# A change to a kernel

A Trainium2 kernel in Tile. Each change is traced through the code before it is run; then its result is given, and at the end why.

## The inputs

From the reference program:

~~~python
kernel_name = 'mk_macaron_d1_jaxref_r8_ac37a9'
_drawn_inputs = setup_inputs
def setup_inputs(seed: int=0):
    np.random.seed(seed)
    _w = jnp.asarray
    def _L0_attn_setup():
        import jax, jax.numpy as jnp
        import numpy as np
        D_MODEL = 128
        NUM_HEADS = 16
        D_K = D_MODEL // NUM_HEADS
        BATCH, SEQ = (2, 256)
        key = jax.random.key(seed)
        k = jax.random.split(key, 5)
        std = np.sqrt(2.0 / (D_MODEL + D_MODEL)).astype(np.float32)
        return {'x': jax.random.normal(k[0], (BATCH, SEQ, D_MODEL), dtype=jnp.float32), 'WQ': jax.random.normal(k[1], (D_MODEL, D_MODEL), dtype=jnp.float32) * std, 'WK': jax.random.normal(k[2], (D_MODEL, D_MODEL), dtype=jnp.float32) * std, 'WV': jax.random.normal(k[3], (D_MODEL, D_MODEL), dtype=jnp.float32) * std, 'WO': jax.random.normal(k[4], (D_MODEL, D_MODEL), dtype=jnp.float32) * std}
    _L0_attn_in = _L0_attn_setup()
    def _L0_ffn_setup():
        import jax, jax.numpy as jnp
        import numpy as np
        B, T, D, H, E, TOPK = (2, 256, 128, 256, 8, 2)
        key = jax.random.key(seed)
        ks = jax.random.split(key, 5)
        s_in = 1.0 / np.sqrt(D)
        s_hid = 1.0 / np.sqrt(H)
        return {'x': jax.random.normal(ks[0], (B, T, D), dtype=jnp.float32), 'gate_w': jax.random.normal(ks[1], (E, D), dtype=jnp.float32) * s_in, 'w1': jax.random.normal(ks[2], (E, H, D), dtype=jnp.float32) * s_in, 'w2': jax.random.normal(ks[3], (E, D, H), dtype=jnp.float32) * s_hid, 'w3': jax.random.normal(ks[4], (E, H, D), dtype=jnp.float32) * s_in}
    _L0_ffn_in = _L0_ffn_setup()
    _d = {'L0_attn_x': _L0_attn_in['x'], 'L0_attn_WQ': _L0_attn_in['WQ'], 'L0_attn_WK': _L0_attn_in['WK'], 'L0_attn_WV': _L0_attn_in['WV'], 'L0_attn_WO': _L0_attn_in['WO'], 'L0_ffn_gate_w': _L0_ffn_in['gate_w'], 'L0_ffn_w1': _L0_ffn_in['w1'], 'L0_ffn_w2': _L0_ffn_in['w2'], 'L0_ffn_w3': _L0_ffn_in['w3']}
    _x0 = _d['L0_attn_x']
    _d['L0_attn_x'] = jax.random.normal(jax.random.fold_in(jax.random.key(seed), 1), (16, 256, 128), dtype=_x0.dtype)
    del _x0
    return _d
def setup_inputs(seed=0):
    import zlib
    import numpy as np
    out = dict(_drawn_inputs(seed))
    spreads = {}
    factors = {}
    for name, (base, spread) in spreads.items():
        noise = np.random.default_rng([zlib.crc32(name.encode()), seed]).standard_normal(out[name].shape)
        drawn = base * np.exp(spread * noise) if base else spread * noise
        out[name] = jnp.asarray(drawn.astype(out[name].dtype))
    for name, factor in factors.items():
        out[name] = (out[name] * factor).astype(out[name].dtype)
    return out
~~~

## The kernel

This version passes the check below.

~~~python
import itertools
from contextlib import ExitStack
import concourse.bass as bass
import concourse.tile as tile
from concourse import mybir
from concourse.bass import ts
from concourse.masks import make_identity
from concourse._compat import with_exitstack
FP = mybir.dt.float32
BF = mybir.dt.bfloat16
I32 = mybir.dt.int32
AF = mybir.ActivationFunctionType
ALU = mybir.AluOpType
AX = mybir.AxisListType
PSUM = bass.MemoryType.PSUM
P = 128
NB, SEQ, D = 16, 256, 128
NH, DK = 16, 8
NE, NHID = 8, 256
NHC = NHID // P
NG = NH // 4
BLK = 512
NBLK = NB * SEQ // BLK
TPB = BLK // P
NT = NB * SEQ // P
EPS = 1e-5
NHALF = 2
HBLK = NBLK // NHALF
HT = NT // NHALF
JG = 3
NJG = 13
NJ = JG * NJG
MASKED = -1e30
@with_exitstack
def macaron_kernel(
    ctx: ExitStack,
    tc: tile.TileContext,
    x: bass.AP,
    wq: bass.AP,
    wk: bass.AP,
    wv: bass.AP,
    wo: bass.AP,
    gate_w: bass.AP,
    w1: bass.AP,
    w3: bass.AP,
    w2: bass.AP,
    out: bass.AP,
):
    nc = tc.nc
    const = ctx.enter_context(tc.tile_pool(name="const", bufs=1))
    xpool = ctx.enter_context(tc.tile_pool(name="xpool", bufs=1))
    tpool = ctx.enter_context(tc.tile_pool(name="tpool", bufs=2))
    work = ctx.enter_context(tc.tile_pool(name="work", bufs=2))
    small = ctx.enter_context(tc.tile_pool(name="small", bufs=3))
    xs = []
    for t in range(NBLK):
        xs.append(xpool.tile([P, TPB, D], FP, tag=f"x{t}", name=f"x{t}"))
    def load_x(h):
        for t in range(h * HBLK, (h + 1) * HBLK):
            nc.sync.dma_start(
                out=xs[t], in_=x[ts(t, BLK), :].rearrange("(c p) d -> p c d", p=P)
            )
    sorted_x = [tc.dram_tile([NJ * P, D], FP, name=f"sorted_x{h}") for h in range(NHALF)]
    sorted_y = [tc.dram_tile([NJ * P, D], FP, name=f"sorted_y{h}") for h in range(NHALF)]
    zeros = const.tile([P, NJG * D], FP)
    nc.vector.memset(zeros, 0.0)
    def clear(h):
        rows = sorted_x[h].rearrange("(p c) d -> p (c d)", p=P)
        for n in range(JG):
            nc.sync.dma_start(out=rows[:, ts(n, NJG * D)], in_=zeros)
    gw_sb = const.tile([D, NE], FP)
    nc.scalar.dma_start(out=gw_sb, in_=gate_w)
    load_x(0)
    clear(0)
    load_x(1)
    w13_sb = const.tile([D, NE, 2, NHID], FP)
    w2_sb = const.tile([P, NHC, NE, D], FP)
    w13_f = w13_sb.rearrange("d e w h -> d (e w h)")
    w2_f = w2_sb.rearrange("p c e d -> p (c e d)")
    for n, w in enumerate((w1, w3)):
        nc.sync.dma_start(out=w13_sb[:, :, n, :], in_=w.rearrange("d (e h) -> d e h", h=NHID))
    nc.sync.dma_start(out=w2_sb, in_=w2)
    clear(1)
    wq_sb = const.tile([D, NG, P], FP)
    wk_sb = const.tile([D, NG, P], FP)
    wv_sb = const.tile([D, D], FP)
    wo_sb = const.tile([D, D], FP)
    nc.sync.dma_start(out=wq_sb.rearrange("d g c -> d (g c)"), in_=wq)
    nc.sync.dma_start(out=wk_sb.rearrange("d g c -> d (g c)"), in_=wk)
    nc.sync.dma_start(out=wv_sb, in_=wv)
    nc.sync.dma_start(out=wo_sb, in_=wo)
    ident = const.tile([P, P], FP)
    make_identity(nc, ident)
    ident_b = const.tile([P, P], BF)
    nc.vector.tensor_copy(ident_b, ident)
    mask_f = const.tile([P, P], FP)
    nc.gpsimd.memset(mask_f, 0.0)
    nc.gpsimd.affine_select(
        out=mask_f,
        in_=mask_f,
        compare_op=ALU.is_ge,
        fill=MASKED,
        base=0,
        pattern=[[-1, P]],
        channel_multiplier=1,
    )
    mask_two = const.tile([P, 2, P], BF)
    for i in range(2):
        nc.vector.tensor_copy(mask_two[:, i, :], mask_f)
    mask_qk = mask_two.rearrange("p i c -> p (i c)")
    k_bias = const.tile([P, 1], FP)
    nc.vector.tensor_reduce(k_bias, ident[:, DK::32], AX.X, ALU.add, negate=True)
    neg_half = const.tile([P, TPB], FP)
    nc.gpsimd.memset(neg_half, -0.5)
    rank = const.tile([P, HT, NE], FP)
    for e in range(NE):
        nc.gpsimd.memset(rank[:, :, e], float(NE - e))
    ones_b = const.tile([P, P], BF)
    nc.vector.memset(ones_b, 1.0)
    before_f = const.tile([P, P], FP)
    nc.gpsimd.memset(before_f, 1.0)
    nc.gpsimd.affine_select(
        out=before_f,
        in_=before_f,
        compare_op=ALU.is_gt,
        fill=0.0,
        base=0,
        pattern=[[1, P]],
        channel_multiplier=-1,
    )
    before_b = const.tile([P, P], BF)
    nc.vector.tensor_copy(before_b, before_f)
    zero8 = const.tile([P, NE], FP)
    nc.vector.memset(zero8, 0.0)
    scans = []
    for i in range(2):
        sc = const.tile([P, NE + HT, NE], FP, tag=f"scan{i}", name=f"scan{i}")
        nc.vector.memset(sc, 0.0)
        scans.append(sc)
    jgrid_i = const.tile([1, NJG * 4, NE], I32)
    nc.gpsimd.iota(
        jgrid_i, pattern=[[JG, NJG], [1, 4], [0, NE]], base=0, channel_multiplier=0
    )
    jgrid = const.tile([1, NJG * 4, NE], FP)
    nc.vector.tensor_copy(jgrid, jgrid_i)
    logits = const.tile([P, NT, NE], FP)
    def moments(t):
        xt = xs[t]
        st = small.tile([P, TPB, 6], FP, tag="bnst", name="st")
        mv = small.tile([P, TPB, 2], FP, tag="bnmv", name="mv")
        for c in range(TPB):
            nc.vector.bn_stats(st[:, c, :], xt[:, c, :])
            nc.vector.bn_aggr(mv[:, c, :], st[:, c, :])
        ve = small.tile([P, TPB], FP, tag="ve", name="ve")
        nc.vector.tensor_scalar(ve, mv[:, :, 1], EPS, None, ALU.add)
        rstd = small.tile([P, TPB], FP, tag="rstd", name="rstd")
        nc.gpsimd.tensor_tensor(rstd, ve, neg_half, ALU.pow)
        return mv, rstd
    def normed_by(t, mv, rstd):
        xn = xpool.tile([P, TPB, D], FP, tag=f"xn{t}", name=f"xn{t}")
        for c in range(TPB):
            nc.vector.tensor_scalar(
                xn[:, c, :],
                xs[t][:, c, :],
                mv[:, c, 0:1],
                rstd[:, c : c + 1],
                ALU.subtract,
                ALU.mult,
            )
        return xn
    def norm(t):
        return normed_by(t, *moments(t))
    def transposed(t, xn, ps):
        pt = ps.tile([P, BLK], FP, tag="misc", name="pt")
        for c in range(TPB):
            nc.tensor.transpose(pt[:, ts(c, P)], xn[:, c, :], ident)
        xnT = tpool.tile([D, BLK], FP, tag=f"xnT{t % 2}", name=f"xnT{t}")
        nc.scalar.copy(xnT, pt)
        return xnT
    def gate_logits(t, xnT, ps):
        pl = ps.tile([P, TPB, NE], FP, tag="misc", name="pl")
        for c in range(TPB):
            nc.tensor.matmul(
                out=pl[:, c, :], lhsT=xnT[:, ts(c, P)], rhs=gw_sb, start=True, stop=True
            )
        nc.vector.tensor_copy(logits[:, ts(t, TPB), :], pl)
    def route(h, ps):
        full = [P, HT, NE]
        lg = logits[:, ts(h, HT), :]
        def new(name, shape=full, dt=FP, bufs=2):
            return work.tile(shape, dt, tag=f"g_{name}", name=name, bufs=bufs)
        def over(v):
            return v.unsqueeze(2).to_broadcast(full)
        def first_max(v, n):
            m = new(f"m{n}", [P, HT])
            nc.vector.tensor_reduce(m, v, AX.X, ALU.max)
            r = new(f"r{n}")
            nc.vector.tensor_tensor(r, v, over(m), ALU.is_equal)
            nc.vector.tensor_tensor(r, r, rank, ALU.mult)
            rm = new(f"rm{n}", [P, HT])
            nc.vector.tensor_reduce(rm, r, AX.X, ALU.max)
            hot = new(f"hot{n}")
            nc.vector.tensor_tensor(hot, r, over(rm), ALU.is_equal)
            return m, hot
        m1, hot1 = first_max(lg, 1)
        rest = new("rest")
        nc.vector.scalar_tensor_tensor(rest, hot1, -3.0e38, lg, ALU.mult, ALU.add)
        m2, hot2 = first_max(rest, 2)
        both = new("both", full, BF)
        nc.vector.tensor_tensor(both, hot1, hot2, ALU.add)
        bf = both.rearrange("p t e -> p (t e)")
        pc = ps.tile([P, HT, NE], FP, tag="misc", name="pc")
        nc.tensor.matmul(
            out=pc.rearrange("p t e -> p (t e)"), lhsT=ones_b, rhs=bf, start=True, stop=True
        )
        pos = ps.tile([P, HT, NE], FP, tag="misc", name="pos")
        nc.tensor.matmul(
            out=pos.rearrange("p t e -> p (t e)"), lhsT=before_b, rhs=bf, start=True, stop=True
        )
        src = scans[0]
        nc.vector.tensor_copy(src[:, NE:, :], pc)
        for n in range(4):
            dst = scans[(n + 1) % 2]
            s = 1 << n
            nc.vector.tensor_tensor(
                dst[:, NE:, :], src[:, NE:, :], src[:, NE - s : NE - s + HT, :], ALU.add
            )
            src = dst
        count = src[:, NE + HT - 1, :]
        ci = new("ci", [P, NE], I32)
        nc.vector.tensor_scalar(ci, count, float(P - 1), None, ALU.add)
        nc.vector.tensor_scalar(ci, ci, 7, None, ALU.arith_shift_right)
        nt = new("nt", [P, NE])
        nc.vector.tensor_copy(nt, ci)
        upto = new("upto", [P, NE])
        nc.vector.tensor_tensor_scan(upto, nt, zero8, 0.0, ALU.add, ALU.add)
        base = new("base", [P, NE])
        nc.vector.tensor_tensor(base, upto, nt, ALU.subtract)
        row = new("row")
        nc.vector.scalar_tensor_tensor(
            row,
            base.unsqueeze(1).to_broadcast(full),
            float(P),
            src[:, NE - 1 : NE - 1 + HT, :],
            ALU.mult,
            ALU.add,
        )
        nc.vector.tensor_tensor(row, row, pos, ALU.add)
        rows = new("rows", [P, 2, HT])
        pick = new("pick")
        for n, hot in enumerate((hot1, hot2)):
            nc.vector.tensor_tensor(pick, hot, row, ALU.mult)
            nc.vector.tensor_reduce(rows[:, n, :], pick, AX.X, ALU.add)
        rowi = new("rowi", [P, 2, HT], I32)
        nc.vector.tensor_copy(rowi, rows)
        past = new("past", [1, NJG * 4, NE])
        nc.vector.tensor_tensor(
            past, jgrid, upto[0:1, :].unsqueeze(1).to_broadcast([1, NJG * 4, NE]), ALU.is_ge
        )
        ej = new("ej", [1, NJG * 4])
        nc.vector.tensor_reduce(ej, past, AX.X, ALU.add)
        eji = new("eji", [1, NJG * 4], I32)
        nc.vector.tensor_scalar(eji, ej, float(NE - 1), None, ALU.min)
        d = new("d", [P, HT])
        nc.vector.tensor_tensor(d, m2, m1, ALU.subtract)
        ex = new("ex", [P, HT])
        nc.scalar.activation(ex, d, AF.Exp)
        den = new("den", [P, HT])
        nc.vector.tensor_scalar(den, ex, 2.0, 2.0, ALU.mult, ALU.add)
        c = new("c", [P, 2, HT])
        nc.vector.reciprocal(c[:, 0, :], den)
        nc.vector.tensor_tensor(c[:, 1, :], ex, c[:, 0, :], ALU.mult)
        return rowi, eji, c
    def scatter(h, xns, rowi):
        key = f"scatter{h}{groups[h]}"
        groups[h] += 1
        for t in range(HT):
            for n in range(2):
                i = nc.gpsimd.indirect_dma_start(
                    out=sorted_x[h],
                    out_offset=bass.IndirectOffsetOnAxis(ap=rowi[:, n, t : t + 1], axis=0),
                    in_=xns[t // TPB][:, t % TPB, :],
                    in_offset=None,
                )
                apart(i, key)
                yield
    groups = [0] * NHALF
    def apart(i, key):
        tc.declare_no_dep(i.ins, group=key, reason="rows of their own")
        tc.add_to_no_dep_group(key, i.ins)
    def experts(h, eji, ps_x, ps_h, ps_t, ps_y):
        loaded, xTs, hs, gs, gTs, es = {}, {}, {}, {}, {}, {}
        ys = {}
        def load(g):
            xg = work.tile([P, JG, D], FP, tag="xg", name="xg", bufs=3)
            nc.sync.dma_start(
                out=xg, in_=sorted_x[h][ts(g, JG * P), :].rearrange("(c p) d -> p c d", p=P)
            )
            loaded[g] = xg
        def turn(g):
            px = ps_x.tile([P, JG, P], FP, tag="x", name="px")
            xg = loaded.pop(g)
            for c in range(JG):
                nc.tensor.transpose(px[:, c, :], xg[:, c, :], ident)
            xT = work.tile([D, JG, P], FP, tag="xgT", name="xgT", bufs=2)
            nc.scalar.copy(xT, px)
            xTs[g] = xT
            _, es[g] = nc.values_load_multi_w_load_instructions(
                eji[0:1, 4 * g : 4 * g + JG],
                engines=[mybir.EngineType.PE],
                min_val=0,
                max_val=NE - 1,
                skip_runtime_bounds_check_because="the values are held within the experts",
            )
        def hidden(j):
            g, c = divmod(j, JG)
            ph = ps_h.tile([P, 2, NHID], FP, tag="h", name="ph")
            nc.tensor.matmul(
                out=ph.rearrange("p w h -> p (w h)"),
                lhsT=xTs[g][:, c, :],
                rhs=w13_f[:, bass.ds(es[g][c] * (2 * NHID), 2 * NHID)],
                start=True,
                stop=True,
            )
            gt = work.tile([P, NHID], FP, tag="gt", name="gt", bufs=3)
            nc.scalar.activation(gt, ph[:, 0, :], AF.Silu)
            nc.vector.tensor_tensor(gt, gt, ph[:, 1, :], ALU.mult)
            gs[j] = gt
        def flip(j):
            pt = ps_t.tile([P, NHC, P], FP, tag="t", name="pgt")
            gt = gs.pop(j)
            for hc in range(NHC):
                nc.tensor.transpose(pt[:, hc, :], gt[:, ts(hc, P)], ident)
            gT = work.tile([P, NHC, P], FP, tag="gT", name="gT", bufs=3)
            nc.vector.tensor_copy(gT, pt)
            gTs[j] = gT
            return gT
        def project(j):
            g, c = divmod(j, JG)
            if c == 0:
                ys[g] = ps_y.tile([P, JG, D], FP, tag="y", name="py")
            gT = gTs.pop(j)
            for hc in range(NHC):
                nc.tensor.matmul(
                    out=ys[g][:, c, :],
                    lhsT=gT[:, hc, :],
                    rhs=w2_f[:, bass.ds(es[g][c] * D + hc * (NE * D), D)],
                    start=(hc == 0),
                    stop=(hc == NHC - 1),
                )
            if c == JG - 1:
                yg = work.tile([P, JG, D], FP, tag="yg", name="yg", bufs=3)
                nc.scalar.copy(yg, ys.pop(g))
                nc.sync.dma_start(
                    out=sorted_y[h][ts(g, JG * P), :].rearrange("(c p) d -> p c d", p=P), in_=yg
                )
        load(0)
        load(1)
        turn(0)
        for j in range(NJ + 2):
            if j < NJ:
                hidden(j)
                if j % JG == 0:
                    g = j // JG
                    if g + 2 < NJG:
                        load(g + 2)
                    if g + 1 < NJG:
                        turn(g + 1)
            gT = flip(j - 1) if 0 <= j - 1 < NJ else None
            if 0 <= j - 2:
                project(j - 2)
            yield gT
    def combine(h, rowi, c, after_block):
        late = []
        def add():
            t, n, yt = late.pop(0)
            b, k = divmod(t, TPB)
            xt = xs[h * HBLK + b]
            nc.vector.scalar_tensor_tensor(
                xt[:, k, :], yt, c[:, n, t : t + 1], xt[:, k, :], ALU.mult, ALU.add
            )
            if k == TPB - 1 and n == 1:
                after_block(h * HBLK + b)
        for t in range(HT):
            for n in range(2):
                yt = work.tile([P, D], FP, tag="yt", name="yt", bufs=8)
                nc.gpsimd.indirect_dma_start(
                    out=yt,
                    out_offset=None,
                    in_=sorted_y[h],
                    in_offset=bass.IndirectOffsetOnAxis(ap=rowi[:, n, t : t + 1], axis=0),
                )
                late.append((t, n, yt))
                if len(late) > 4:
                    add()
                yield
        while late:
            add()
    tick = const.tile([P, 1], FP)
    def step_after(result, transfers):
        nc.gpsimd.tensor_copy(tick, result)
        next(transfers, None)
    def ffn(routes, beside, between=lambda: None):
        with (
            tc.tile_pool(name="ps_x", bufs=2, space=PSUM) as ps_x,
            tc.tile_pool(name="ps_h", bufs=2, space=PSUM) as ps_h,
            tc.tile_pool(name="ps_t", bufs=2, space=PSUM) as ps_t,
            tc.tile_pool(name="ps_y", bufs=2, space=PSUM) as ps_y,
        ):
            for h, (_, eji, _) in enumerate(routes):
                with tc.manual_schedule(engines={mybir.EngineType.PE, mybir.EngineType.Pool}):
                    for j, gT in enumerate(experts(h, eji, ps_x, ps_h, ps_t, ps_y)):
                        if gT is not None:
                            step_after(gT[:, 0, 0:1], beside[h])
                        if h == 0 and j == 4:
                            between()
                for _ in beside[h]:
                    pass
    def attention(transfers):
        with (
            tc.tile_pool(name="ps_s", bufs=1, space=PSUM) as ps_s,
            tc.tile_pool(name="ps_o", bufs=1, space=PSUM) as ps_o,
            tc.tile_pool(name="ps_m", bufs=3, space=PSUM) as ps_m,
        ):
            NP = NH // 2
            normed, xns, routes = {}, [], []
            qps, kps, qms = {}, {}, {}
            moves = [transfers]
            def project(b):
                if b % 2 == 0:
                    xn = norm(b // 2)
                    yield
                    normed[b // 2] = transposed(b // 2, xn, ps_m)
                    yield
                xT = normed[b // 2][:, ts(b % 2, SEQ)]
                va = vaugs[b % 3]
                pv = ps_m.tile([P, 2, D], FP, tag="misc", name="pv")
                for kt in range(2):
                    nc.tensor.matmul(
                        out=pv[:, kt, :], lhsT=xT[:, ts(kt, P)], rhs=wv_sb, start=True, stop=True
                    )
                va6 = va.rearrange("p k (j m i) c -> p (k j) m i c", j=2, m=2)
                pv6 = pv.rearrange("p k (j m i c) -> p (k j) m i c", j=2, m=2, i=4)
                for m in range(2):
                    nc.scalar.copy(va6[:, :, m, :, 16 * m : 16 * m + DK], pv6[:, :, m, :, :])
                yield
                qp = qps[b] = work.tile([P, NG, SEQ], FP, tag="qp", name="qp", bufs=3)
                kp = kps[b] = work.tile([P, NG, SEQ], FP, tag="kp", name="kp", bufs=3)
                for jj in range(NG // 2):
                    for w_sb, to in ((wq_sb, qp), (wk_sb, kp)):
                        pp = ps_m.tile([P, 2, SEQ], FP, tag="misc", name="pp")
                        for i in range(2):
                            nc.tensor.matmul(
                                out=pp[:, i, :],
                                lhsT=w_sb[:, 2 * jj + i, :],
                                rhs=xT,
                                start=True,
                                stop=True,
                            )
                        if to is qp:
                            nc.scalar.copy(to[:, ts(jj, 2), :], pp)
                        else:
                            nc.scalar.activation(to[:, ts(jj, 2), :], pp, AF.Identity, bias=k_bias)
                        yield
            def first_scores(b, p, s):
                j, i0 = p // 2, 2 * (p % 2)
                qp, kp = qps[b], kps[b]
                for to, q, k in ((slice(0, 256), 1, slice(0, 256)), (slice(256, 384), 0, slice(0, 128))):
                    for u in range(2):
                        r = slice(32 * (i0 + u), 32 * (i0 + u) + 32)
                        nc.tensor.matmul(
                            out=s[:, u, to],
                            lhsT=qp[r, j, ts(q, P)],
                            rhs=kp[r, j, k],
                            start=(q == 1),
                            stop=False,
                        )
                    yield
            def second_scores(b, p, s):
                j, i0 = p // 2, 2 * (p % 2)
                qm, kp = qms[b], kps[b]
                for to, k, q in ((slice(0, 128), 1, slice(128, 256)), (slice(128, 384), 0, slice(0, 256))):
                    for u in range(2):
                        r = slice(32 * (i0 + u), 32 * (i0 + u) + 32)
                        nc.tensor.matmul(
                            out=s[:, u, to],
                            lhsT=kp[r, j, ts(k, P)],
                            rhs=qm[r, j, q],
                            start=True,
                            stop=True,
                        )
                    yield
            def maxima(b, p, s):
                j, i0 = p // 2, 2 * (p % 2)
                for u in range(2):
                    nc.tensor.matmul(
                        out=s[:, u, 128:384], lhsT=ident_b, rhs=mask_qk, start=False, stop=True
                    )
                m = mpads[b % 2]
                for q, cols in ((1, slice(0, 256)), (0, slice(256, 384))):
                    nc.vector.tensor_reduce(
                        m[:, q, j, i0 : i0 + 2, DK], s[:, :, cols], AX.X, ALU.max
                    )
            def weights(s):
                pT = work.tile([P, 2, 384], FP, tag="pT", name="pT", bufs=5)
                nc.scalar.activation(pT, s[:, :, 0:384], AF.Exp, scale=DK**-0.5)
                for u in range(2):
                    nc.gpsimd.affine_select(
                        out=pT[:, u, 0:256].rearrange("p (n q) -> p n q", q=P),
                        in_=pT[:, u, 0:256].rearrange("p (n q) -> p n q", q=P),
                        compare_op=ALU.is_ge,
                        fill=0.0,
                        base=0,
                        pattern=[[0, 2], [1, P]],
                        channel_multiplier=-1,
                    )
                next(moves[0], None)
                return pT
            def scores(b, p):
                s2 = ps_s.tile([P, 2, 512], FP, tag="w", name="sw") if b >= 0 else None
                s1 = ps_s.tile([P, 2, 512], FP, tag="m", name="sm") if b + 1 < NB else None
                one = first_scores(b + 1, p ^ 1, s1) if s1 is not None else iter(())
                two = second_scores(b, p, s2) if s2 is not None else iter(())
                for _ in range(2):
                    next(one, None)
                    next(two, None)
                if s1 is not None:
                    maxima(b + 1, p ^ 1, s1)
                return weights(s2) if s2 is not None else None
            def fold(b, jj):
                m = mpads[b % 2]
                if jj == 0:
                    qms[b] = work.tile([P, NG, SEQ], FP, tag="qm", name="qm")
                pm = ps_m.tile([P, 2, SEQ], FP, tag="misc", name="pm")
                for i in range(2):
                    for q in range(2):
                        nc.tensor.transpose(
                            pm[:, i, ts(q, P)],
                            m[:, q, 2 * jj + i, :, :].rearrange("p i c -> p (i c)"),
                            ident,
                        )
                nc.vector.tensor_tensor(
                    qms[b][:, ts(jj, 2), :], qps[b][:, ts(jj, 2), :], pm, ALU.add
                )
            def values(b, j, pTs, o):
                va = vaugs[b % 3]
                for kt, at, q in ((0, slice(128, 384), slice(0, 256)), (1, slice(0, 128), slice(128, 256))):
                    for i in range(4):
                        nc.tensor.matmul(
                            out=o[32 * i : 32 * i + 32, j // 2, q],
                            lhsT=va[:, kt, 4 * j + i, :],
                            rhs=pTs[i // 2][:, i % 2, at],
                            start=(j % 2 == 0 and kt == 0),
                            stop=(j % 2 == 1 and kt == 1),
                        )
            def finish(b, o):
                oT = work.tile([P, 2, SEQ], FP, tag="oT", name="oT")
                nc.scalar.copy(oT, o)
                yield
                pq = ps_m.tile([P, 2, 2, P], FP, tag="misc", name="pq")
                for q in range(2):
                    for jj in range(2):
                        nc.tensor.transpose(pq[:, q, jj, :], oT[:, jj, ts(q, P)], ident)
                heads = pq.rearrange("p q j (i m c) -> p (q j) i m c", i=4, m=2)
                rc = small.tile([P, 4, 4, 2], FP, tag="rc", name="rc")
                nc.vector.reciprocal(rc, heads[:, :, :, :, DK])
                on = work.tile([P, 2, D], FP, tag="on", name="on")
                on6 = on.rearrange("p q (j m i c) -> p (q j) m i c", j=2, m=2, i=4)
                for m in range(2):
                    nc.vector.tensor_tensor(
                        on6[:, :, m, :, :],
                        heads[:, :, :, m, 0:DK],
                        rc[:, :, :, m].unsqueeze(3).to_broadcast([P, 4, 4, DK]),
                        ALU.mult,
                    )
                yield
                pt = ps_m.tile([D, SEQ], FP, tag="misc", name="pt_o")
                for q in range(2):
                    nc.tensor.transpose(pt[:, ts(q, P)], on[:, q, :], ident)
                onT = work.tile([D, SEQ], FP, tag="onT", name="onT")
                nc.scalar.copy(onT, pt)
                yield
                po = ps_m.tile([P, 2, D], FP, tag="misc", name="po")
                for q in range(2):
                    nc.tensor.matmul(
                        out=po[:, q, :], lhsT=onT[:, ts(q, P)], rhs=wo_sb, start=True, stop=True
                    )
                xb = xs[b // 2][:, ts(b % 2, 2), :]
                nc.vector.tensor_tensor(xb, xb, po, ALU.add)
                if b % 2:
                    t = b // 2
                    xn = norm(t)
                    yield
                    yield
                    xnT = transposed(t, xn, ps_m)
                    yield
                    gate_logits(t, xnT, ps_m)
                    xns.append(xn)
                    if t % HBLK == HBLK - 1:
                        yield
                        h = t // HBLK
                        routes.append(route(h, ps_m))
                        moves[0] = itertools.chain(
                            moves[0], scatter(h, xns[h * HBLK :], routes[h][0])
                        )
            for b in range(2):
                for _ in project(b):
                    pass
            for p in range(NP):
                scores(-1, p)
            fold(0, 0)
            before, late, last = None, iter(()), None
            for b in range(NB):
                coming = project(b + 2) if b + 2 < NB else iter(())
                o = None
                pTs = []
                for p in range(NP):
                    pTs.append(scores(b, p))
                    if p == 0 and last is not None:
                        values(b - 1, NG - 1, *last)
                        late = finish(b - 1, last[1])
                    next(coming, None)
                    if p == 1:
                        fold(b, 1)
                    if p == 5 and b + 1 < NB:
                        fold(b + 1, 0)
                    next(late, None)
                    if p and p % 2 == 0:
                        if o is None:
                            o = ps_o.tile([P, 2, SEQ], FP, tag="o", name="o")
                        values(b, p // 2 - 1, pTs[p - 2 : p], o)
                for _ in coming:
                    pass
                last = (pTs[NP - 2 :], o)
            values(NB - 1, NG - 1, *last)
            late = itertools.chain(late, finish(NB - 1, last[1]))
            for _ in late:
                pass
            return routes, moves[0]
    routes, moves = [], []
    with (
        tc.tile_pool(name="ps_first", bufs=4, space=PSUM) as ps,
        tc.manual_schedule(
            engines={
                mybir.EngineType.PE,
                mybir.EngineType.DVE,
                mybir.EngineType.Activation,
            }
        ),
    ):
        for h in range(NHALF):
            blocks = range(h * HBLK, (h + 1) * HBLK)
            xns, xnTs = [], []
            at = moments(blocks[0])
            for t in blocks:
                following = moments(t + 1) if t + 1 in blocks else None
                xns.append(normed_by(t, *at))
                xnTs.append(transposed(t, xns[-1], ps))
                if t > blocks[0]:
                    gate_logits(t - 1, xnTs[-2], ps)
                at = following
                if h == 1:
                    for _ in range(2 * HT // HBLK):
                        next(moves[0], None)
            gate_logits(blocks[-1], xnTs[-1], ps)
            routes.append(route(h, ps))
            moves.append(scatter(h, xns, routes[h][0]))
    mpads, vaugs = [], []
    def prepare():
        for i in range(2):
            mp = const.tile([P, 2, NG, 4, 32], FP, tag=f"mpad{i}", name=f"mpad{i}")
            nc.gpsimd.memset(mp, 0.0)
            mpads.append(mp)
        for i in range(3):
            va = const.tile([P, 2, NH, 32], FP, tag=f"vaug{i}", name=f"vaug{i}")
            nc.gpsimd.memset(va, 0.0)
            va6 = va.rearrange("p k (j m i) c -> p (k j) m i c", j=2, m=2)
            for m in range(2):
                nc.gpsimd.memset(va6[:, :, m, :, 16 * m + DK], 1.0)
            vaugs.append(va)
    def back(h, routes, after_block):
        return combine(h, routes[h][0], routes[h][2], after_block)
    def store(t):
        nc.sync.dma_start(
            out=out[ts(t, BLK), :].rearrange("(c p) d -> p c d", p=P), in_=xs[t]
        )
    none = lambda t: None
    ffn(routes, (moves[1], back(0, routes, none)), prepare)
    with tc.manual_schedule(engines={mybir.EngineType.PE, mybir.EngineType.Pool}):
        routes, left = attention(back(1, routes, none))
    ffn(routes, (left, back(0, routes, store)))
    for _ in back(1, routes, store):
        pass
def kernel(**inputs):
    import numpy as np
    import concourse.bacc as bacc
    from concourse.bass_utils import run_bass_kernel_spmd
    def given(name):
        return np.asarray(inputs[f"L0_{name}"])
    def heads(w):
        padded = np.zeros((D, NH, 32), w.dtype)
        padded[:, :, :DK] = w.reshape(D, NH, DK)
        return padded.reshape(D, NH * 32)
    laid = {
        "x": given("attn_x").reshape(NB * SEQ, D),
        "wq": heads(given("attn_WQ")),
        "wk": heads(given("attn_WK")),
        "wv": given("attn_WV"),
        "wo": given("attn_WO"),
        "gate_w": given("ffn_gate_w").T,
        "w1": given("ffn_w1").transpose(2, 0, 1).reshape(D, NE * NHID),
        "w3": given("ffn_w3").transpose(2, 0, 1).reshape(D, NE * NHID),
        "w2": given("ffn_w2").transpose(2, 0, 1).reshape(NHC, P, NE, D).transpose(1, 0, 2, 3),
    }
    nc = bacc.Bacc("TRN2", target_bir_lowering=False, num_devices=1)
    arrays, args = {}, []
    for name, a in laid.items():
        a = np.ascontiguousarray(a)
        arrays[f"in_{name}"] = a
        args.append(
            nc.dram_tensor(f"in_{name}", a.shape, mybir.dt.from_np(a.dtype), kind="ExternalInput").ap()
        )
    args.append(nc.dram_tensor("out_y", (NB * SEQ, D), FP, kind="ExternalOutput").ap())
    with tile.TileContext(nc) as tc:
        macaron_kernel(tc, *args)
    r = run_bass_kernel_spmd(nc, [arrays], core_ids=[0])
    return r.results[0]["out_y"].reshape(NB, SEQ, D)
~~~

## The check

Each version is built for the chip and then run in the instruction-level simulator with its race detector on. The run must end, and the outputs must be finite and agree with the reference within bounds. A version can fail by a data race, a semaphore race, a deadlock, NaN or inf, wrong values, a read of memory that it has not written, or a refusal by the build. The simulator fills memory that was never written with NaN and refuses most reads of bytes that still belong to an earlier tile. Tile gives a tile its slot at its first write; tiles of one tag take their slots in the order in which the code first writes them, while other ready work may be reordered; a deadlock over slots is found when the kernel is built. The race detector takes semaphore waits and drains, with what follows from them, as order. Queue order serves between TensorE's matmuls and transposes, except in the row-tile case below; on another engine it does not order a compute instruction's write after an earlier compute instruction's read, whatever the distance. It also counts as data races, when nothing orders them, two engines on one PSUM bank and 32-partition quadrant, reads included; two matmuls from different row tiles of one tiling mode into one bank and quadrant; and two Pool instructions in which different Q7 cores both read or both write the same 16 partitions, the cores being counted from each operand's start partition. A wait on an engine's compute instruction covers its earlier compute instructions. Most reads of SBUF or PSUM bytes last written under another tensor's name are refused, padding included.

## Change 1, to the kernel above

~~~diff
--- before.py
+++ after.py
@@ -145,10 +145,20 @@
     nc.vector.tensor_copy(jgrid, jgrid_i)
     logits = const.tile([P, NT, NE], FP)
     def moments(t):
+        return finished(moments_in_steps(t))
+    def finished(steps):
+        while True:
+            try:
+                next(steps)
+            except StopIteration as e:
+                return e.value
+    def moments_in_steps(t):
         xt = xs[t]
         st = small.tile([P, TPB, 6], FP, tag="bnst", name="st")
         mv = small.tile([P, TPB, 2], FP, tag="bnmv", name="mv")
         for c in range(TPB):
+            if c == TPB // 2:
+                yield
             nc.vector.bn_stats(st[:, c, :], xt[:, c, :])
             nc.vector.bn_aggr(mv[:, c, :], st[:, c, :])
         ve = small.tile([P, TPB], FP, tag="ve", name="ve")
@@ -168,8 +178,10 @@
                 ALU.mult,
             )
         return xn
-    def norm(t):
-        return normed_by(t, *moments(t))
+    def norm_in_steps(t):
+        mv, rstd = yield from moments_in_steps(t)
+        yield
+        return normed_by(t, mv, rstd)
     def transposed(t, xn, ps):
         pt = ps.tile([P, BLK], FP, tag="misc", name="pt")
         for c in range(TPB):
@@ -185,6 +197,8 @@
             )
         nc.vector.tensor_copy(logits[:, ts(t, TPB), :], pl)
     def route(h, ps):
+        return finished(route_in_steps(h, ps))
+    def route_in_steps(h, ps):
         full = [P, HT, NE]
         lg = logits[:, ts(h, HT), :]
         def new(name, shape=full, dt=FP, bufs=2):
@@ -203,9 +217,11 @@
             nc.vector.tensor_tensor(hot, r, over(rm), ALU.is_equal)
             return m, hot
         m1, hot1 = first_max(lg, 1)
+        yield
         rest = new("rest")
         nc.vector.scalar_tensor_tensor(rest, hot1, -3.0e38, lg, ALU.mult, ALU.add)
         m2, hot2 = first_max(rest, 2)
+        yield
         both = new("both", full, BF)
         nc.vector.tensor_tensor(both, hot1, hot2, ALU.add)
         bf = both.rearrange("p t e -> p (t e)")
@@ -217,6 +233,7 @@
         nc.tensor.matmul(
             out=pos.rearrange("p t e -> p (t e)"), lhsT=before_b, rhs=bf, start=True, stop=True
         )
+        yield
         src = scans[0]
         nc.vector.tensor_copy(src[:, NE:, :], pc)
         for n in range(4):
@@ -226,6 +243,7 @@
                 dst[:, NE:, :], src[:, NE:, :], src[:, NE - s : NE - s + HT, :], ALU.add
             )
             src = dst
+        yield
         count = src[:, NE + HT - 1, :]
         ci = new("ci", [P, NE], I32)
         nc.vector.tensor_scalar(ci, count, float(P - 1), None, ALU.add)
@@ -246,6 +264,7 @@
             ALU.add,
         )
         nc.vector.tensor_tensor(row, row, pos, ALU.add)
+        yield
         rows = new("rows", [P, 2, HT])
         pick = new("pick")
         for n, hot in enumerate((hot1, hot2)):
@@ -253,6 +272,7 @@
             nc.vector.tensor_reduce(rows[:, n, :], pick, AX.X, ALU.add)
         rowi = new("rowi", [P, 2, HT], I32)
         nc.vector.tensor_copy(rowi, rows)
+        yield
         past = new("past", [1, NJG * 4, NE])
         nc.vector.tensor_tensor(
             past, jgrid, upto[0:1, :].unsqueeze(1).to_broadcast([1, NJG * 4, NE]), ALU.is_ge
@@ -423,14 +443,15 @@
             tc.tile_pool(name="ps_m", bufs=3, space=PSUM) as ps_m,
         ):
             NP = NH // 2
-            normed, xns, routes = {}, [], []
+            normed, ahead, xns, routes = {}, {}, [], []
             qps, kps, qms = {}, {}, {}
             moves = [transfers]
+            def ready(t):
+                ahead[t] = yield from norm_in_steps(t)
+                yield
             def project(b):
                 if b % 2 == 0:
-                    xn = norm(b // 2)
-                    yield
-                    normed[b // 2] = transposed(b // 2, xn, ps_m)
+                    normed[b // 2] = transposed(b // 2, ahead[b // 2], ps_m)
                     yield
                 xT = normed[b // 2][:, ts(b % 2, SEQ)]
                 va = vaugs[b % 3]
@@ -589,8 +610,8 @@
                 nc.vector.tensor_tensor(xb, xb, po, ALU.add)
                 if b % 2:
                     t = b // 2
-                    xn = norm(t)
                     yield
+                    xn = yield from norm_in_steps(t)
                     yield
                     xnT = transposed(t, xn, ps_m)
                     yield
@@ -599,26 +620,31 @@
                     if t % HBLK == HBLK - 1:
                         yield
                         h = t // HBLK
-                        routes.append(route(h, ps_m))
+                        routes.append((yield from route_in_steps(h, ps_m)))
                         moves[0] = itertools.chain(
                             moves[0], scatter(h, xns[h * HBLK :], routes[h][0])
                         )
+            finished(ready(0))
             for b in range(2):
-                for _ in project(b):
-                    pass
+                finished(project(b))
+            finished(ready(1))
             for p in range(NP):
                 scores(-1, p)
             fold(0, 0)
             before, late, last = None, iter(()), None
             for b in range(NB):
                 coming = project(b + 2) if b + 2 < NB else iter(())
+                if b % 2 and b + 3 < NB:
+                    coming = itertools.chain(coming, ready((b + 3) // 2))
                 o = None
                 pTs = []
                 for p in range(NP):
                     pTs.append(scores(b, p))
                     if p == 0 and last is not None:
                         values(b - 1, NG - 1, *last)
-                        late = finish(b - 1, last[1])
+                        ending = finish(b - 1, last[1])
+                        next(ending)
+                        late = itertools.chain(late, ending)
                     next(coming, None)
                     if p == 1:
                         fold(b, 1)
@@ -686,7 +712,14 @@
         )
     none = lambda t: None
     ffn(routes, (moves[1], back(0, routes, none)), prepare)
-    with tc.manual_schedule(engines={mybir.EngineType.PE, mybir.EngineType.Pool}):
+    with tc.manual_schedule(
+        engines={
+            mybir.EngineType.PE,
+            mybir.EngineType.Pool,
+            mybir.EngineType.DVE,
+            mybir.EngineType.Activation,
+        }
+    ):
         routes, left = attention(back(1, routes, none))
     ffn(routes, (left, back(0, routes, store)))
     for _ in back(1, routes, store):
~~~

### Trace

1. Hunks in order.
 a. `moments` becomes `finished(moments_in_steps(t))`, with a `yield` at `c == TPB // 2`; tags bnst, bnmv, ve, rstd (3 slots each).
 b. `norm` is replaced by `norm_in_steps`; tag `xn{t}` (1 slot).
 c. `route` becomes `route_in_steps` with six yields; `g_*` tags (2 slots), PSUM `pc` and `pos` of tag misc (3 slots), `scans`.
 d. `ready(t)` fills `ahead[t]`; `project` reads `ahead[b // 2]`.
 e. `finish` yields, then norms in steps, and routes in steps.
 f. `ready(0)` and `ready(1)` are called before the loop, and the loop chains `ready((b + 3) // 2)` to `coming`; `late` becomes a chain, with one `next(ending)` up front.
 g. Attention's manual schedule adds DVE and Activation.

2. Names and return values. `finished` returns `e.value`, so `moments` still gives `(mv, rstd)` and `route` gives `rowi, eji, c`. The two callers of `norm` (`project` and `finish`) are both replaced. In the first phase `moments` and `route` emit the same instructions as before.

3. Does every `project(b)` with even b find `ahead[b // 2]`? `ready(0)` precedes project(0) and project(1); `ready(1)` precedes the loop, whose b=0 trip runs project(2). At b=1, project(3) has five yields (pv, four pp) for p=0..4; p=5, 6, 7 take ready(2) through its three yields, the last after `ahead[2]` is set. b=2 starts project(4) with `ahead[2]`. A middle trip, b=5, makes ready(4) for project(8) at b=6. The last, b=11, makes ready(7) for project(14) at b=12; b=13 has b+3=16 and chains nothing. `for _ in coming: pass` drains any rest. Every key is set.

4. Does `ready` read xs too early? `ready(4)` runs one b earlier than the old norm, and xs[4..7] still receive `combine(1)` adds, stepped by `next(moves[0], None)` in `weights`. Combine has 32 yields; `scores(-1, p)` steps none. b=0..3 give 8 each, 32 in all; the step at b=4, p=0 runs `while late: add()`. ready(4) begins at b=5, p=5, after all the adds. xs[0..3] were completed when the first `ffn` drained `beside[1]`. The attention add to xs[t] by finish(2t) begins in trip 2t+1, and ready(t) ran in trip 2t-3. Values are the old ones.

5. Steps of `finish`. An odd b with t % 4 == 3 has yields: 1 oT, 2 on, 3 onT, 4 after the xb add, 5 mid-moments, 6 moments, 7 xn, 8 xnT, 9 gate, 10 m1, 11 m2, 12 pc/pos, 13 scans, 14 row, 15 rowi, then the end. finish(7) starts at b=8, p=0 with yields 1 and 2, then p=1..7 give 3..9. At b=9, p=0, `next(ending)` brings finish(8) to its yield 1, and the chain moves finish(7) to 10; p=1..5 give 11..15; at p=6 finish(7) ends and finish(8) reaches 2; p=7 gives 3. At b=10, p=0, finish(8) ends and finish(9) goes on to 2. finish(9) is over by p=7. Nothing in the chain is dropped.

6. Can `o` (one slot) block? `values(b - 1, NG - 1, *last)` is followed by `next(ending)`, which emits `nc.scalar.copy(oT, o)` at p=0. The new `o` is first written at p=2. Even with finish(7) still pending at b=9, that copy is out. oT(8) stays until p=6 of b=9, and oT(9) comes at b=10, so two slots suffice. This closes at `next(ending)`.

7. Can misc's three slots block under in-order queues? Every other misc tile (pv, pp, pm, pq, pt_o, po, pt, pl) is written and read between two yields. Only `pc` and `pos` cross yields. For h=0 they are written at b=9, p=2. At p=3 project(11) uses one pp, whose read follows at once; then `tensor_copy(src[:, NE:, :], pc)` releases pc. At p=4 another pp is used, then `tensor_tensor(row, row, pos, ALU.add)` releases pos. The folds are at p=1 and p=5, outside that stretch. At most three are live, and even a strict rotation holds: the second pp takes pc's slot. The h=1 route runs in the final drain, alone.

8. Other slots under DVE and Activation order. `s1` and `s2` (one slot each) are consumed inside `scores`, by `maxima` and `weights`. pT has at most three live of five. qp and kp hold b, b+1, b+2 in three slots: qp(b-1) ended at fold(b-1,1), kp(b-1) at p=7 of b-1. qm holds two of two. yt holds at most five of eight. Moments tiles: ready runs in odd trips at p=5..7 and finish's norm in even ones at p=3..5, so three slots suffice. xnT: at b=2t+2, normed[t+2] and finish's xnT(t) share a two-slot tag. Each engine's order follows the text, and each reader stands after its writer there, so no wait points backwards.

9. `xn{t}` has one slot. First-phase holders feed scatter(0) and scatter(1), the latter drained in the first `ffn`. The `ready` tile's last read is `transposed` in project(2t), before finish's norm of t. finish's tile is read by the scatter and has no successor. The slot passes on each time.

10. Routing state. `g_rowi` and `g_c` have two slots: the new route 0 at b=9 takes the first phase's half-0 slot, whose readers ended in the first `ffn`; half 1's combine ended at b=4. `scans` serve one route at a time. `logits` of blocks 0..3 are complete at yield 9, before route 0's first read. No foreign instruction changes them between steps.

11. Does the later scatter(0) finish before `experts(0)` loads sorted_x[0]? It is appended to `moves[0]` at b=9, p=6. The remaining `weights` calls are one at b=9 and 48 in b=10..15: 49 against 32 indirect DMAs. scatter(1) stays in `left`, drained in the second `ffn` beside half 0. All rows of half 0 are emitted first.

12. Races. No new operand type or partition start appears; the Pool `pow` still works on whole tiles from partition 0. PE keeps its text order, and row-tiled scores still write only their own `s` banks. The Trainium skill says ScalarE and VectorE queues are strict FIFO, yet that a same-engine read-after-write there is not safe without a semaphore; the code has no hand-written waits, so the semaphores come from access tracking, and the added yields alter no tile's access record.

13. Weighing. The riskiest new access is `pos` held across two yields in a three-slot tag; it closes at the `row` add at b=9, p=4, with only two pp tiles between. Next is ready(4) against combine's adds, closed by the drain at b=4, p=0. No fault remains, so the forecast is that the version builds, runs to the end and agrees with the reference.

Verdict before the run: it passes the check (chance of passing: 88 in 100).

### Result

The version passed the check. It also gave the right result on a Trainium2 chip.

## Why change 1 passed

A near version deadlocked:

~~~text
DeadlockException: Deadlock detected!
Tile o_5215 (needed by I-5216, InstMatmult from kernel.py::570) is waiting for a slot of tag 'o' (without tag= or offset=, a tile's tag is its name) of pool 'ps_o' (bufs=1); all of that tag's slots are held by o_4942.
If the tiles on a line above must be live at the same time, raise bufs= for their tag or give some of them another tag.
  line 755, in kernel: with tile.TileContext(nc) as tc:
~~~

From that version to this one:

~~~diff
--- before.py
+++ after.py
@@ -643,5 +643,7 @@
                     if p == 0 and last is not None:
                         values(b - 1, NG - 1, *last)
-                        late = itertools.chain(late, finish(b - 1, last[1]))
+                        ending = finish(b - 1, last[1])
+                        next(ending)
+                        late = itertools.chain(late, ending)
                     next(coming, None)
                     if p == 1:
~~~

The tightest place is `ps_o`, opened with `bufs=1`. `values` first writes a trip's `o` at p=2, and the previous `o` is free only after `nc.scalar.copy(oT, o)`, the first instruction of its `finish`.

The routed `finish(7)` now has 15 yields. With a plain chain each pass takes one step, so eight are used at p=0..7 of b=8 and seven remain when b=9 begins. `finish(8)` would then start only at p=7 of b=9, five pairs after the new `o` is needed. PE and Activation both follow text order here. The new `o`'s matmul would wait for a copy that stands behind Exp work, which itself needs later score matmuls.

The near version shows this: `o_5215`, needed by the matmul `I-5216`, waits for tag `'o'` while `o_4942` holds the slot. The message gives the tiles but not the trip; b=9 is likely.

`next(ending)` emits that one copy at p=0, whatever remains in `late`. The earlier kernel was protected by `late = finish(b - 1, last[1])`, followed by `next(late, None)` in the same pass. The rule is the message's: a tile waits while its tag's slots are all held. The place of the copy comes from the code.

The trace in hindsight. Step 6 decided it, with step 5's counts, which recount correctly: yields 10 to 15 of `finish(7)` fall at p=0..5 of b=9 and it ends at p=6.

Step 4, "`ready(t)` ran in trip 2t-3", is false for t=0 and t=1: `finished(ready(0))` and `finished(ready(1))` run before the loop, so the conclusion stands.

Step 8, "so no wait points backwards", does not follow from readers standing after their writers. The near version has that too, yet a slot's release stood after the next claim.

Step 13 ranks `pos` as riskiest; the near run shows that `o` was the place that broke.

The pass settles the three-slot `misc` doubt and the order of combine's adds for this schedule.

To carry over. When generators that release single-slot tiles are chained instead of replaced, count the longest one's remaining steps and check that the next one's releasing instruction is still emitted before the slot's next first write.
